# A change to a kernel

A Trainium2 kernel in raw Bass. Each change is traced through the code before it is run; then its result is given, and at the end why.

## The inputs

From the reference program:

~~~python
kernel_name = 'mk_prb_d1_jaxref_r8_91d995'
~~~

The reference program's inputs, by name, type and shape:

~~~text
L0_attn_x: float32 [2, 1024, 128]
L0_attn_qkv_w: float32 [384, 128]
L0_attn_qkv_b: float32 [384]
L0_attn_out_w: float32 [128, 128]
L0_attn_out_b: float32 [128]
L0_ffn_Wqkv: float32 [6, 128, 3072]
L0_ffn_q_scale: float32 [6, 64]
L0_ffn_k_scale: float32 [6, 64]
L0_ffn_Wo: float32 [6, 1024, 128]
L0_ffn_ln_g: float32 [6, 128]
L0_ffn_ln_b: float32 [6, 128]
L0_ffn_W1: float32 [6, 128, 682]
L0_ffn_b1: float32 [6, 682]
L0_ffn_W2: float32 [6, 341, 128]
L0_ffn_b2: float32 [6, 128]
~~~

## The kernel

This version passes the check below. Parts that the changes do not touch are left out, as marked.

~~~python
from contextlib import ExitStack
import concourse.bass as bass
from concourse import mybir
F32 = mybir.dt.float32
BF16 = mybir.dt.bfloat16
I32 = mybir.dt.int32
ALU = mybir.AluOpType
ACT = mybir.ActivationFunctionType
AX = mybir.AxisListType
ds = bass.ds
P = 128
BANK = 512
EPS = 1e-5
B, T = 2, 1024
TOK = B * T
TILES = TOK // P
HEADS, HD = 16, 8
K_TOP = int(0.7 * T)
FILL = -10000.0
GROUPS = B * HEADS
QT = T // P
HALF = QT // 2
KBLK = T // P
UNITS = GROUPS * QT
SC = 2.0 ** -40
EXP_SCALE = HD ** -0.5 / SC
# ... lines 27 to 29 left out
LANE = 32
# ... lines 31 to 35 left out
class Steps:
    def __init__(self, eng, sem, base=0):
        self.eng, self.sem, self.base, self.n = eng, sem, base, 0
    def did(self, ins):
        self.n += 1
        ins.then_inc(self.sem, 1)
    def wait(self):
        self.eng.wait_ge(self.sem, self.base + self.n)
def front(nc, ctx, A, M):
    sem = lambda n: ctx.enter_context(nc.semaphore(n))
    ps = M["ps"]
    with ExitStack() as own:
# ... lines 48 to 89 left out
        s_r = sem("front_rests")
# ... lines 91 to 97 left out
        with nc.Block() as block:
# ... lines 99 to 218 left out
            def _(act):
# ... lines 220 to 226 left out
                for g in range(G):
                    act.wait_ge(s_qk, 2 * g + 2)
                    nc.scalar.activation(col(M["q_t"], g), bank(g), ACT.Identity, bias=bqs[:], scale=SC).then_inc(s_qke, 1)
                    nc.scalar.activation(col(M["k_t"], g), bank(4 + g), ACT.Identity, bias=bk[:],
                                         accum_out=k_sum[:, g // 2, g % 2:g % 2 + 1]).then_inc(s_qke, 1)
# ... lines 232 to 251 left out
def topk_attention(nc, ctx, M):
    ps = M["ps"]
# ... lines 254 to 264 left out
    s_pv = sem("products_ready")
# ... lines 266 to 272 left out
    with ExitStack() as own:
        sb = lambda n, s, d=F32: own.enter_context(nc.sbuf_tensor(n, s, d))
# ... lines 275 to 277 left out
        S = sb("scores", [P, 2, QT, T])
        drop = sb("drops", [P, QT, T], BF16)
        Y = sb("near", [P, 2, T], I32)
        ET = sb("exps_t_a", [P, 2, KBLK, P])
# ... lines 282 to 296 left out
        below = sb("below", [P, GROUPS, QT], I32)
        top8 = sb("top8", [P, GROUPS, QT, 8])
        kth = sb("kth", [P, GROUPS, QT])
# ... lines 300 to 302 left out
        bad, nxt = S[:, 0, 0, 0:UNITS], S[:, 0, 0, UNITS:2 * UNITS]
        rden = S[:, 0, 1, 0:UNITS].rearrange("p (t h) -> p t h", h=HEADS)
# ... lines 305 to 314 stand in the diff
            for j in tiles:
                i = QT * n + j
                if i >= 2:
                    pe.wait_ge(s_ev, i - 1)
                for h in range(2):
                    mm = nc.tensor.matmul(ps[:, BANK * (2 * (j % 2) + h):BANK * (2 * (j % 2) + h + 1)],
                                          qs[:, n % SLOTS, P * j:P * (j + 1)],
                                          ks[:, n % SLOTS, BANK * h:BANK * (h + 1)], start=True, stop=True)
                mm.then_inc(s_sc, 1)
        def masked_t(pe, n, j):
            i = QT * n + j
            pe.wait_ge(s_mk, i + 1)
            for h in range(2):
                if i >= 1:
                    pe.wait_ge(s_ex, 2 * i + h - 1)
                for c in range(4 * h, 4 * h + 4):
# ... lines 331 to 333 left out
                    mm = nc.tensor.matmul(out, drop[:, j, P * c:P * (c + 1)], M["minus_i"][:], start=False, stop=True)
                mm.then_inc(s_st, 1)
        def pv(pe, n, j):
# ... lines 337 to 343 left out
            for c in range(KBLK):
                lane = LANE * (c % 4)
                mm = nc.tensor.matmul(ps[lane:lane + LANE, o:o + P], M["vh"][:, n % 2, c, :], ET[:, j % 2, c, :],
                                      start=(c < 4), stop=(c >= 4))
            mm.then_inc(s_pv, 1)
        def lane_sums(pe, n, half):
            pe.wait_ge(s_po, 2 * n + half + 1)
            for q in range(4):
                o = BANK * (6 + half) + 16 * q
                mm = nc.tensor.matmul(ps[:, o:o + HD + 1], part[:, half, P * q:P * (q + 1)], M["lanes"][:],
                                      start=True, stop=True)
            mm.then_inc(s_pt, 1)
        def pe_period(pe, n):
            for what, j in PE_PLAN:
                if what == SCORES and within(n + 2):
                    scores(pe, n + 2, (j,))
                elif what == MASKED and within(n - 1):
# ... lines 361 to 368 stand in the diff
                act.wait_ge(s_th, 3 * n + k)
            for j in tiles:
# ... lines 371 to 378 left out
                nc.scalar.activation(junk_a[:, j % 2, :], S[:, g, j, :], ACT.Sign, bias=at,
                                     accum_out=cnt[:, g, k, j:j + 1]).then_inc(s_ct, 1)
# ... lines 381 to 385 left out
        def exps(act, n, j):
            i = QT * n + j
            if i >= 2:
                act.wait_ge(s_pv, i - 1)
            for h in range(2):
                act.wait_ge(s_st, 2 * i + h + 1)
                nc.scalar.activation(ET[:, j % 2, 4 * h:4 * h + 4, :], ps[:, BANK * (4 + h):BANK * (5 + h)], ACT.Exp,
                                     scale=EXP_SCALE).then_inc(s_ex, 1)
        def products_out(act, n, half):
            act.wait_ge(s_pv, QT * n + 4 * half + 4)
# ... lines 396 to 403 stand in the diff
                tiles = tuple(range(done[what], done[what] + m))
                done[what] += m
                if what in (ONE, TWO, THREE) and within(n + 1):
                    count(act, n + 1, what, tiles)
                elif what == DIST and within(n + 1):
                    distances(act, n + 1, tiles)
                elif what == EXP and within(n - 1):
# ... lines 411 to 414 left out
        def evacuate(dve, n, j):
# ... lines 416 to 418 left out
            V.tensor_scalar(S[:, n % 2, j, :], ps[:, 2 * BANK * (j % 2):2 * BANK * (j % 2 + 1)], 1.0, None,
                            ALU.mult, ALU.max, accum_out=mx[:, n, j:j + 1]).then_inc(s_ev, 1)
# ... lines 421 to 450 left out
        def exact_count(dve, n):
            g = n % 2
            for j in range(QT):
# ... lines 454 to 458 left out
                V.tensor_scalar(junk_d[:, j % 4, :], S[:, g, j, :], 0.0, None, ALU.is_ge, ALU.add,
                                accum_out=num[:, g, j:j + 1]).then_inc(s_num, 1)
# ... lines 461 to 539 left out
        def marks(dve, st):
# ... lines 541 to 567 left out
            for b in range(B):
                half = slice(UNITS // B * b, UNITS // B * (b + 1))
# ... lines 570 to 572 left out
        def normalise(dve, st):
# ... lines 574 to 579 left out
            for b in range(B):
                half = slice(QT * b, QT * (b + 1))
# ... lines 582 to 584 left out
        with nc.Block() as block:
            @block.gpsimd
            def _(pool):
                def v_head(n):
                    if n >= 2:
                        pool.wait_ge(s_pv, QT * (n - 1))
# ... lines 591 to 596 left out
            def _(sp):
# ... lines 598 to 608 left out
                            sp.dma_start(ks[row:row + HD, n % SLOTS, :], M["k_parts"][head, k, tokens]).then_inc(ready, 16)
                for n in range(GROUPS):
# ... lines 611 to 617 stand in the diff
                for n in range(-2, GROUPS + 1):
                    act_period(act, n)
            @block.vector
            def _(dve):
                st = Steps(dve, s_v)
                for n in range(-2, GROUPS + 2):
                    dve_period(dve, st, n)
                normalise(dve, st)
def repair(nc, M):
    ps = M["ps"]
    V = nc.vector
# ... lines 629 to 631 left out
    with ExitStack() as own:
        sb = lambda n, s, d=F32: own.enter_context(nc.sbuf_tensor(n, s, d))
# ... lines 634 to 636 left out
        before, before_f = sb("marks_before", [1, UNITS], I32), sb("marks_before_f", [1, UNITS])
        qr, vr = sb("q_unit", [P, P]), sb("v_unit", [P, KBLK, HD + 1])
        S, W, X, E = (sb(n, [P, T]) for n in ("r_scores", "r_left", "r_sparse", "r_exps"))
# ... lines 640 to 648 left out
        s_e = sem("r_exps_ready")
        s_t = sem("r_turned")
        s_te = sem("r_turned_out")
        s_pv = sem("r_products")
# ... lines 653 to 664 left out
                        eng.sem_inc(M["passed"], 1)
                    eng.sem_inc(M["passed"], 1)
            with eng.Else():
                eng.sem_inc(M["passed"], 1)
            eng.sem_inc(M["passed"], 1)
# ... lines 670 to 733 left out
                        dve.sem_inc(M["passed"], 1)
# ... lines 735 to 741 left out
                        dve.sem_inc(M["passed"], 1)
                        V.max(t8[:], W[:]).then_inc(s_d, 1)
                        dve.wait_ge(s_d, DVE_STEPS * k + 2 * i + 3)
                        dve.sem_inc(M["passed"], 1)
# ... lines 746 to 780 left out
BH, BD = 16, 64
INNER = BH * BD
WIN = 32
PAIRS = BH // 2
# ... lines 785 to 787 left out
MASKED = -1e30
# ... lines 789 to 791 left out
def local_transformer(nc, ctx, A, M):
    ps = M["ps"]
    sem = lambda n: ctx.enter_context(nc.semaphore(n))
    xa, xb = M["xa"], M["xb"]
    V = nc.vector
    with ExitStack() as own:
        sb = lambda n, s, d=F32: own.enter_context(nc.sbuf_tensor(n, s, d))
# ... lines 799 to 804 left out
        scales = sb("qk_scales", [P, 4, BD])
        V_SLOTS = 4
        rot = sb("rotary", [P, 4, QT, BD])
        rot_l = sb("rotary_scaled", [P, 4, QT, BD])
        mask = sb("masks", [P, QT, 2 * WIN])
        unseen = sb("masks_added", [P, QT, 2 * WIN], BF16)
# ... lines 811 to 819 stand in the diff
        vt = sb("v_tok", [P, V_SLOTS, 2, 512])
        v2 = sb("v_windows", [P, 2, 4, 512])
        inside = sb("has_window_before", [P, QT])
        rq = sb("rnorm_q_scaled", [P, 2, BH])
        less = sb("less_max", [P, BH])
        pe_ = sb("exps_b", [P, BH, 2 * WIN])
        pt = sb("exps_t", [P, PAIRS, P])
        cn = sb("ctx_b", [P, PAIRS, 2, BD])
        ct = sb("ctx_bt", [P, PAIRS, P])
        mxb, sumb, rsum = (sb(n, [P, BH]) for n in ("max_b", "sum_b", "rsum_b"))
# ... lines 830 to 842 left out
        s_q = sem("b_qk_projected")
        s_v = sem("b_v_projected")
        s_sq = sem("b_squared")
        s_qn = sem("b_qk_normed")
        s_r = sem("b_q_rotated")
        s_sin = sem("b_k_sin_ready")
        s_rk = sem("b_k_rotated")
        s_f = sem("b_ring_filled")
        s_c = sem("b_ring_emptied")
# ... lines 852 to 854 left out
        s_un = sem("b_masks_added_ready")
        s_e = sem("b_exps")
        s_v2 = (sem("b_v_windows_ready_even"), sem("b_v_windows_ready_odd"))
        s_pv = sem("b_pv")
        s_co = sem("b_ctx")
        s_y = sem("b_out_projected")
        s_yo = sem("b_attention_added")
        s_1 = sem("b_dve_norm_steps")
# ... lines 863 to 874 left out
        s_ge = sem("b_gelu")
        s_h = sem("b_hidden")
        s_o = sem("b_mlp_out")
# ... lines 878 to 880 left out
        CREDIT = 12
        V2_CREDIT = 768
# ... lines 883 to 889 stand in the diff
        def steady(table, step, what, t):
            return table[what, t] if isinstance(t, int) else table[what, 5] + step * (t - 5)
        def emptied(l, what, t, i):
            return 160 * l + steady(PLACE, 10, what, t) + i + 1 + CREDIT
# ... lines 894 to 900 stand in the diff
        def periods(eng, l, prologue, period, epilogue):
# ... lines 902 to 912 stand in the diff
        LATE = G - 1
        norm_bank = lambda g: cols(ps, g if g < LATE else 4)
        def within(t):
            return not isinstance(t, int) or 0 <= t < TILES
        with nc.Block() as block:
            @block.sync
            def _(sp):
# ... lines 920 to 926 stand in the diff
                    sp.dma_start(w_qkv[:], A["b_wqkv"][ds(l, 1)].rearrange("l p n -> (l p) n")).then_inc(s_wq, 16)
                    sp.dma_start(scales[:], A["b_scales"][ds(l, 1)].rearrange("l p a d -> (l p) a d")).then_inc(s_sc, 16)
                def weights_out(l):
                    sp.dma_start(w_o[:], A["b_wo"][ds(l, 1)].rearrange("l p c n -> (l p) c n")).then_inc(s_wo, 16)
                def weights_mlp(l):
                    for t, a in ((w1, "b_w1"), (w2, "b_w2"), (b1, "b_b1"), (vecs, "b_vecs")):
                        src = A[a][ds(l, 1)]
                        src = src.rearrange("l p c n -> (l p) c n") if a == "b_w2" else src.rearrange("l p n -> (l p) n")
                        sp.dma_start(t[:], src).then_inc(s_wf, 16)
                def v_windows(l, t1, p):
                    n = TILES * l + t1
                    sp.wait_ge(s_pv, n + 1)
                    sp.sem_inc(M["passed"], 1)
                    sp.wait_ge(s_c, emptied(l, V_, t1, 1))
                    for par in range(2):
                        for w in range(4):
# ... lines 943 to 946 left out
                            sp.dma_start(v2[lo + WIN:lo + 2 * WIN, p, w:w + 1, :], src).then_inc(s_v2[p], 16)
                            sp.dma_start(v2[lo:lo + WIN, p, w:w + 1, :], old).then_inc(s_v2[p], 16)
# ... lines 949 to 955 left out
                def period(l, t, p):
                    if within(t + 2):
                        v_windows(l, t + 2, p)
                def section(l):
                    periods(sp, l, prologue, period, lambda l: None)
                    sp.sem_inc(M["passed"], 1)
                    nxt = (l + 1) % DEPTH
                    sp.wait_ge(s_v, 4 + 2 * TILES * (l + 1))
                    sp.sem_inc(M["passed"], 1)
                    sp.wait_ge(s_rot, 4 * (l + 1))
                    sp.sem_inc(M["passed"], 1)
                    weights_attention(nxt)
                    sp.wait_ge(s_y, TILES * (l + 1))
                    sp.sem_inc(M["passed"], 1)
                    weights_out(nxt)
                    sp.wait_ge(s_fo, G + G * (l + 1))
                    sp.sem_inc(M["passed"], 1)
# ... lines 973 to 979 left out
            def _(pool):
# ... lines 981 to 985 left out
                def rotated_k(l, t1):
                    n = TILES * l + t1
                    pool.wait_ge(s_qn, 2 * n + 4)
# ... lines 989 to 1002 stand in the diff
                def period(l, t, p):
                    if within(t + 2):
                        rotated_k(l, t + 2)
                def section(l):
                    pool.wait_ge(s_sc, 16 * (l + 1))
                    pool.wait_ge(s_yo, TILES * l + 1)
                    for i in range(4):
                        nc.gpsimd.tensor_tensor(rot_l[:, i], rot[:, i], scales[:, ds(i, 1), :].to_broadcast([P, QT, BD]),
# ... lines 1011 to 1014 left out
                    for g in range(G):
# ... lines 1016 to 1018 left out
                        pool.sem_inc(M["passed"], 1)
                        nc.gpsimd.tensor_scalar(cols(xs, g), cols(xc, g), vecs[:, 0:1], vecs[:, 1:2],
                                                ALU.mult, ALU.add).then_inc(s_xn, 1)
                layers(pool, section)
            @block.tensor
# ... lines 1024 to 1040 stand in the diff
                                         start=True, stop=True).then_inc(s_v, 1)
                def turn(l, t, kind, src, halves=(0, 1)):
                    for i in halves:
                        free(l, kind, t, i)
# ... lines 1045 to 1056 stand in the diff
                        at = BANK * (6 + h % 2) + 64 * (h // 2)
                        for w in range(4):
                            mm = nc.tensor.matmul(ps[WIN * w:WIN * (w + 1), at:at + 64], left(half, h // 2, w),
                                                  right(half, h // 2, w), start=start, stop=True,
                                                  skip_group_check=not start)
                    return mm
                def scores(l, t, p):
# ... lines 1064 to 1066 left out
                    for r in range(2):
                        nc.tensor.matmul(ps[:, BANK * (6 + r):BANK * (7 + r)], ident_b[:],
                                         unseen[:, ds(t % QT, 1), :].to_broadcast([P, PAIRS, 2 * WIN]),
                                         start=True, stop=False, skip_group_check=True)
                    pe.wait_ge(s_c, emptied(l, TK_, t, 1))
# ... lines 1072 to 1095 stand in the diff
                    mm.then_inc(s_y, 1)
                def mean(l, g):
                    pe.wait_ge(s_x, 2 * G * l + 2 * g + 2)
                    nc.tensor.matmul(norm_bank(g), M["mean_w"][:], cols(xs, g), start=True, stop=True).then_inc(s_mean, 1)
                def variance(l, g):
# ... lines 1101 to 1122 stand in the diff
                            mean(l, g)
# ... lines 1124 to 1143 stand in the diff
                    periods(pe, l, prologue, period, epilogue)
                    pe.wait_ge(s_wf, 64 * (l + 1))
                    pe.wait_ge(s_sd, G * l + LATE)
# ... lines 1147 to 1155 left out
                def up(l, g):
                    pe.wait_ge(s_xn, G * l + g + 1)
                    for c, (o, m) in enumerate(CH):
                        pe.wait_ge(s_ge, 3 * (G * l + g) + c + 1)
                        nc.tensor.matmul(ps[0:m, BANK * (1 + c):BANK * (2 + c)], w1[:, DI + o:DI + o + m], cols(xs, g),
                                         start=True, stop=True).then_inc(s_g, 1)
                        pe.wait_ge(s_h, 3 * (G * l + g) + c + 1)
                        nc.tensor.matmul(ps[0:m, BANK * (5 + c):BANK * (6 + c)], w1[:, o:o + m], cols(xs, g),
                                         start=True, stop=True).then_inc(s_a, 1)
                def down(l, g):
                    pe.wait_ge(s_fo, G + G * l + g)
                    for c, (o, m) in enumerate(CH):
                        pe.wait_ge(s_h, 3 + 3 * (G * l + g) + c + 1)
                        mm = nc.tensor.matmul(ps[:, 0:BANK], w2[0:m, c, :], hid[0:m, g % 2, c, :],
                                              start=(c == 0), stop=(c == 2))
                    mm.then_inc(s_o, 1)
                layers(pe, section)
            @block.scalar
            def _(act):
                def stage(l, t1, p1):
                    n = TILES * l + t1
                    b, at = tile_at(t1)
                    act.wait_ge(s_v, 2 * n + 2)
                    for lo, sh in ((0, 1), (64, 0)):
                        src = xa[lo:lo + 64, ds(b, 1), ds(at + sh, P)].rearrange("p b t -> p (b t)")
                        nc.scalar.copy(xst[lo:lo + 64, p1, :], src).then_inc(s_xst, 1)
                def halo(l, t, p):
                    n = TILES * l + t
                    act.wait_ge(s_s, n + 1)
                    if isinstance(t, int) and t == 0:
                        act.wait_ge(s_c, 160 * l + CREDIT)
                    else:
                        act.wait_ge(s_c, emptied(l, TK_, t - 1, 1))
                    act.sem_inc(M["passed"], 1)
                    nc.scalar.activation(k_t[:, p, :, 0:WIN], k_t[:, 1 - p, :, P:P + WIN], ACT.Identity,
                                         scale=inside[:, ds(t % QT, 1)]).then_inc(s_halo, 1)
                def out_of_ring(i, dst):
                    nc.scalar.activation(dst, ring(i), ACT.Identity).then_inc(s_c, 1)
                def squares(l, t, i):
                    n = TILES * l + t
                    if i == 0 and not (isinstance(t, int) and t == 0):
                        act.wait_ge(s_1, N_STEPS * n - N_STEPS + 4)
                        act.sem_inc(M["passed"], 1)
                    act.wait_ge(s_q, 2 * n + i + 1)
                    nc.scalar.activation(sq[:, BH * i:BH * (i + 1), :], ps[:, 2 * BANK * i:2 * BANK * (i + 1)],
                                         ACT.Square).then_inc(s_sq, 1)
                def v_out(l, t, p, halves=(0, 1)):
                    n = TILES * l + t
                    act.wait_ge(s_v2[p], 128 * (n - p) - 256 + V2_CREDIT)
                    act.wait_ge(s_v2[1 - p], 128 * (n + p) - 256 + V2_CREDIT)
                    for i in halves:
                        act.wait_ge(s_v, 4 + 2 * n + i + 1)
                        out_of_ring(i, vt[:, ds(t % V_SLOTS, 1), i, :])
                def turned_out(l, t, what, dst, halves=(0, 1)):
                    for i in halves:
                        act.wait_ge(s_f, filled(l, what, t, i))
                        out_of_ring(i, dst(slice(4 * i, 4 * i + 4)))
                def exps(l, t, p):
                    act.wait_ge(s_sub, TILES * l + t + 1)
                    act.sem_inc(M["passed"], 1)
# ... lines 1216 to 1255 stand in the diff
                def epilogue(l):
                    turned_out(l, TILES - 1, CT_, lambda c: ct[:, c, :])
                def section(l):
                    act.wait_ge(s_fo, G * (l + 1))
                    periods(act, l, prologue, period, epilogue)
# ... lines 1261 to 1268 left out
                def shifted(l, g):
                    b, at = g * BANK // T, g * BANK % T
                    act.wait_ge(s_yo, TILES * l + 4 * g + 5)
# ... lines 1272 to 1280 left out
                def gelus(l, g):
                    for c, (o, m) in enumerate(CH):
                        act.wait_ge(s_g, 3 * (G * l + g) + c + 1)
                        act.wait_ge(s_h, 3 * (G * l + g) + c + 1)
                        nc.scalar.activation(gel[0:m, c, :], ps[0:m, BANK * (1 + c):BANK * (2 + c)], ACT.Gelu,
                                             bias=b1[0:m, 3 + c:4 + c]).then_inc(s_ge, 1)
                act.wait_ge(s_const, 3)
                act.wait_ge(s_un, 4)
                layers(act, section)
            @block.vector
            def _(dve):
                def norms(l, t1, p1):
# ... lines 1293 to 1297 left out
                    st.wait()
                    st.did(V.tensor_scalar(ss[:], ss[:], 1e-24, None, ALU.max))
                    st.wait()
                    st.did(V.tensor_scalar(yr[:].bitcast(I32), ss[:].bitcast(I32), -0.5, RSQRT_BITS, ALU.mult, ALU.add))
                    st.did(V.tensor_scalar(a_half[:], ss[:], -0.5, None, ALU.mult))
                    st.wait()
                    for _ in range(3):
                        st.did(V.tensor_tensor(tr[:], yr[:], yr[:], ALU.mult))
                        st.wait()
                        st.did(V.tensor_tensor(tr[:], tr[:], a_half[:], ALU.mult))
                        st.wait()
                        st.did(V.scalar_tensor_tensor(out=yr[:], in0=tr[:], scalar=1.5, in1=yr[:], op0=ALU.add, op1=ALU.mult))
                        st.wait()
                    st.did(V.tensor_scalar(rq[:, p1, :], yr[:, 0:BH], QK_SCALE, None, ALU.mult))
                    assert st.n == N_STEPS, st.n
                def normed_k(l, t1):
                    n = TILES * l + t1
# ... lines 1315 to 1344 stand in the diff
                    st.wait()
                    V.scalar_tensor_tensor(out=less[:], in0=mxb[:], scalar=-1.0, in1=rq[:, p, :],
                                           op0=ALU.mult, op1=ALU.mult).then_inc(s_sub, 1)
                def row_sums(l, t):
# ... lines 1349 to 1355 stand in the diff
                    dve.wait_ge(s_2, S_STEPS * (n + 1))
                    dve.wait_ge(s_pv, 2 + n + 1)
                    for r in range(2):
                        ins = V.tensor_tensor(
                            cn[:, :, r, :], ps[:, BANK * (6 + r):BANK * (7 + r)].rearrange("p (c e) -> p c e", e=BD),
                            rsum[:].rearrange("p (c r) -> p r c", r=2)[:, r, :].unsqueeze(2).to_broadcast([P, PAIRS, BD]),
                            ALU.mult)
                    ins.then_inc(s_co, 1)
                def added(l, t):
                    n = TILES * l + t
                    b, at = tile_at(t)
                    dve.wait_ge(s_y, n + 1)
                    x = lambda s: s[:, ds(b, 1), ds(at + 1, P)].rearrange("p b t -> p (b t)")
# ... lines 1369 to 1394 stand in the diff
                def section(l):
                    dve.wait_ge(s_rot, 4 * (l + 1))
                    periods(dve, l, prologue, period, epilogue)
# ... lines 1398 to 1415 left out
                def hidden(l, g):
                    dve.wait_ge(s_o, G * l + g + 1)
                    for c, (o, m) in enumerate(CH):
                        dve.wait_ge(s_ge, 3 + 3 * (G * l + g) + c + 1)
                        dve.wait_ge(s_a, 3 * (G * l + g) + c + 1)
                        V.scalar_tensor_tensor(out=hid[0:m, g % 2, c, :], in0=ps[0:m, BANK * (5 + c):BANK * (6 + c)],
                                               scalar=b1[0:m, c:c + 1], in1=gel[0:m, c, :],
                                               op0=ALU.add, op1=ALU.mult).then_inc(s_h, 1)
# ... lines 1424 to 1435 left out
def join(nc, A, M, out):
    ps = M["ps"]
    V = nc.vector
    with ExitStack() as own:
        sb = lambda n, s: own.enter_context(nc.sbuf_tensor(n, s, F32))
        sem = lambda n: own.enter_context(nc.semaphore(n))
        x0, w, bias = sb("x_again", [P, TOK]), sb("w_out_a", [P, P]), sb("b_out_a", [P, 1])
        ct, y = sb("ctx_a_t", [P, TOK]), sb("y", [P, TOK])
        s_ld, s_t, s_te, s_y, s_1, s_out = (sem(n) for n in (
            "join_loads", "join_turned", "join_turned_out", "join_projected", "join_added", "join_stores"))
        col = lambda t, g: t[:, BANK * g:BANK * (g + 1)]
        with nc.Block() as block:
# ... lines 1448 to 1456 left out
            def _(pe):
                for g in range(G):
                    for t in range(4 * g, 4 * g + 4):
                        mm = nc.tensor.transpose(ps[:, P * t:P * (t + 1)], M["ctx"][:, t, :], M["ident"][:])
# ... lines 1461 to 1481 left out
def build(nc, A, out):
    with ExitStack() as ctx:
        sb = lambda n, s, d=F32: ctx.enter_context(nc.sbuf_tensor(n, s, d))
        M = {
            "ps": ctx.enter_context(nc.psum_tensor("ps", [P, 8 * BANK], F32)),
# ... lines 1487 to 1489 left out
        M["passed"] = ctx.enter_context(nc.semaphore("waits_passed"))
        with ExitStack() as own:
# ... lines 1492 to 1496 left out
            with ExitStack() as early:
                se = lambda n, s, d=F32: early.enter_context(nc.sbuf_tensor(n, s, d))
                M.update({
# ... lines 1500 to 1502 left out
                    "parts": early.enter_context(nc.semaphore("parts_ready")),
# ... lines 1504 to 1515 left out
    half = np.arange(0, BD, 2, dtype=f)
# ... lines 1517 to 1521 left out
    scale = (base[None, :] ** power[:, None]).astype(f)
# ... lines 1523 to 1572 left out
~~~

## The check

Each version is built for the chip and then run in the instruction-level simulator with its race detector on. The run must end, and the outputs must be finite and agree with the reference within bounds. A version can fail by a data race, a semaphore race, a deadlock, NaN or inf, wrong values, a read of memory that it has not written, or a refusal by the build. The simulator fills memory that was never written with NaN and refuses most reads of bytes that still belong to an earlier tile. The race detector takes semaphore waits and drains, with what follows from them, as order. Queue order serves between TensorE's matmuls and transposes, except in the row-tile case below; on another engine it does not order a compute instruction's write after an earlier compute instruction's read, whatever the distance. It also counts as data races, when nothing orders them, two engines on one PSUM bank and 32-partition quadrant, reads included; two matmuls from different row tiles of one tiling mode into one bank and quadrant; and two Pool instructions in which different Q7 cores both read or both write the same 16 partitions, the cores being counted from each operand's start partition. A wait on an engine's compute instruction covers its earlier compute instructions. Most reads of SBUF or PSUM bytes last written under another tensor's name are refused, padding included.

## Change 1, to the kernel above

~~~diff
--- before.py
+++ after.py
@@ -305,10 +305,10 @@
         V = nc.vector
         within = lambda n: 0 <= n < GROUPS
         SCORES, MASKED, WITH_V, SUMS = range(4)
-        PE_PLAN = ((MASKED, 0), (SCORES, 0), (SCORES, 1), (MASKED, 1), (WITH_V, 0), (MASKED, 2), (WITH_V, 1), (MASKED, 3),
-                   (WITH_V, 2), (MASKED, 4), (WITH_V, 3), (SUMS, 0), (SCORES, 2), (SCORES, 3), (MASKED, 5), (WITH_V, 4),
+        PE_PLAN = ((MASKED, 0), (SUMS, 1), (SCORES, 0), (SCORES, 1), (MASKED, 1), (WITH_V, 0), (MASKED, 2), (WITH_V, 1), (MASKED, 3),
+                   (WITH_V, 2), (MASKED, 4), (WITH_V, 3), (SCORES, 2), (SUMS, 0), (SCORES, 3), (MASKED, 5), (WITH_V, 4),
                    (SCORES, 4), (MASKED, 6), (WITH_V, 5), (SCORES, 5), (SCORES, 6), (MASKED, 7), (WITH_V, 6),
-                   (SCORES, 7), (WITH_V, 7), (SUMS, 1))
+                   (SCORES, 7), (WITH_V, 7))
         def scores(pe, n, tiles):
             if tiles[0] == 0:
                 pe.wait_ge(s_qk[n % SLOTS], 32 * SPLIT * SPLIT * (n // SLOTS + 1))
@@ -361,8 +361,8 @@
                     masked_t(pe, n - 1, j)
                 elif what == WITH_V and within(n - 1):
                     pv(pe, n - 1, j)
-                elif what == SUMS and within(n - 1):
-                    lane_sums(pe, n - 1, j)
+                elif what == SUMS and within(n - 1 - j):
+                    lane_sums(pe, n - 1 - j, j)
         def count(act, n, k, tiles):
             b, h, g = n // HEADS, n % HEADS, n % 2
             if k > 0 and tiles[0] == 0:
@@ -396,8 +396,8 @@
             nc.scalar.activation(part[:, half, :], ps[:, BANK * (6 + half):BANK * (7 + half)],
                                  ACT.Identity).then_inc(s_po, 1)
         ONE, TWO, THREE, DIST, EXP, OUT = range(6)
-        PLAN = ((ONE, 6), (EXP, 1), (ONE, 2), (EXP, 1), (TWO, 6), (EXP, 1), (TWO, 2), (EXP, 1), (OUT, 1), (THREE, 6),
-                (EXP, 1), (THREE, 2), (EXP, 1), (DIST, 3), (EXP, 1), (DIST, 3), (EXP, 1), (DIST, 2), (OUT, 1))
+        PLAN = ((ONE, 6), (EXP, 1), (ONE, 2), (EXP, 1), (TWO, 6), (EXP, 1), (TWO, 2), (EXP, 1), (THREE, 3), (OUT, 1),
+                (THREE, 3), (EXP, 1), (THREE, 2), (EXP, 1), (DIST, 3), (EXP, 1), (DIST, 3), (EXP, 1), (DIST, 2), (OUT, 1))
         def act_period(act, n):
             done = [0] * 6
             for what, m in PLAN:
@@ -611,7 +611,7 @@
                     stacks(n)
             @block.tensor
             def _(pe):
-                for n in range(-2, GROUPS + 1):
+                for n in range(-2, GROUPS + 2):
                     pe_period(pe, n)
             @block.scalar
             def _(act):
@@ -811,9 +811,11 @@
         ident_b = sb("ident_bf16", [P, P], BF16)
         xst = sb("x_tile", [P, 2, P])
         sq = sb("squares", [P, 2 * BH, BD])
-        qk = sb("qk_normed", [P, 2 * BH, BD])
-        rc = sb("qk_cos", [P, 2 * BH, BD])
-        rs = sb("qk_sin", [P, 2 * BH, BD])
+        kn = sb("k_normed", [P, BH, BD])
+        rc = sb("k_cos", [P, BH, BD])
+        rs = sb("k_sin", [P, BH, BD])
+        rq_cos, rq_sin = sb("q_cos", [P, BH, BD]), sb("q_sin", [P, BH, BD])
+        q_rot = sb("q_rotated", [P, 2, BH, BD])
         ss, a_half, yr, tr = (sb(n, [P, 2 * BH]) for n in ("sum_sq", "neg_half", "rnorm", "newton"))
         q_t = sb("q_tt", [P, PAIRS, P])
         k_t = sb("k_tt", [P, 2, PAIRS, WIN + P])
@@ -883,7 +885,7 @@
         V_, CT_, PT_, TQ_, TK_ = "v", "ctx turned", "probs turned", "q turned", "k turned"
         USES = [(V_, 0), (V_, 1), (TQ_, 0), (TK_, 0)]
         for n_ in range(TILES + 1):
-            in_period = ((CT_, n_ - 1), (V_, n_ + 2), (PT_, n_), (TQ_, n_ + 1), (TK_, n_ + 1))
+            in_period = ((CT_, n_ - 1), (PT_, n_), (TQ_, n_ + 1), (TK_, n_ + 1), (V_, n_ + 2))
             USES += [(what, t) for what, t in in_period if 0 <= t < TILES]
         PLACE = {use: 2 * i for i, use in enumerate(USES)}
         FILLS = {use: 2 * i for i, use in enumerate(u for u in USES if u[0] != V_)}
@@ -894,7 +896,7 @@
         def filled(l, what, t, i):
             return 8 * TILES * l + steady(FILLS, 8, what, t) + i + 1 + 2
         H2 = BD // 2
-        N_STEPS, S_STEPS = 3 + 13 + 1, 2
+        N_STEPS, S_STEPS = 3 + 13 + 1, 3
         def layers(eng, section):
             with eng.Fori(0, DEPTH) as l:
                 section(l)
@@ -902,11 +904,11 @@
             prologue(l)
             period(l, 0, 0)
             period(l, 1, 1)
-            with eng.Fori(0, TILES // 2 - 2) as i:
+            with eng.Fori(0, TILES // 2 - 3) as i:
                 period(l, 2 * i + 2, 0)
                 period(l, 2 * i + 3, 1)
-            period(l, TILES - 2, 0)
-            period(l, TILES - 1, 1)
+            for t in range(TILES - 4, TILES):
+                period(l, t, t % 2)
             epilogue(l)
         cols = lambda t, g: t[:, BANK * g:BANK * (g + 1)]
         EARLY = range(G - 1)
@@ -920,7 +922,7 @@
                 sp.dma_start(rot[:], A["b_rot"]).then_inc(s_fix, 16)
                 sp.dma_start(mask[:], A["b_mask"]).then_inc(s_fix, 16)
                 for s, k in ((s_v, 4), (s_qn, 2), (s_c, CREDIT), (s_yo, 1), (s_co, 1), (s_fo, G), (s_s, 2),
-                             (s_f, 2), (s_pv, 2), (s_h, 3), (s_ge, 3), (s_o, 2), (s_e, 1),
+                             (s_f, 2), (s_pv, 2), (s_h, 3), (s_ge, 3), (s_o, 2), (s_e, 2),
                              (s_v2[0], V2_CREDIT), (s_v2[1], V2_CREDIT)):
                     sp.sem_inc(s, k)
                 def weights_attention(l):
@@ -989,14 +991,14 @@
                     if not (isinstance(t1, int) and t1 == 0):
                         pool.wait_ge(s_rk, n)
                         pool.wait_ge(s_f, filled(l, TK_, t1 - 1, 1))
-                    nc.gpsimd.tensor_tensor(rc[:, BH:, :], qk[:, BH:, :],
+                    nc.gpsimd.tensor_tensor(rc[:], kn[:],
                                             rot_l[:, 2, ds(t1 % QT, 1), :].to_broadcast([P, BH, BD]), ALU.mult).then_inc(s_sin, 1)
                     for a in range(2):
                         nc.gpsimd.tensor_tensor(
-                            rs[:, BH:, H2 * a:H2 * (a + 1)], qk[:, BH:, H2 * (1 - a):H2 * (2 - a)],
+                            rs[:, :, H2 * a:H2 * (a + 1)], kn[:, :, H2 * (1 - a):H2 * (2 - a)],
                             rot_l[:, 3, ds(t1 % QT, 1), H2 * a:H2 * (a + 1)].to_broadcast([P, BH, H2]), ALU.mult).then_inc(s_sin, 1)
                     pool.wait_ge(s_sin, 3 * n + 3)
-                    nc.gpsimd.tensor_tensor(rs[:, BH:, :], rs[:, BH:, :], rc[:, BH:, :], ALU.add).then_inc(s_rk, 1)
+                    nc.gpsimd.tensor_tensor(rs[:], rs[:], rc[:], ALU.add).then_inc(s_rk, 1)
                 def prologue(l):
                     rotated_k(l, 0)
                     rotated_k(l, 1)
@@ -1024,17 +1026,15 @@
             def _(pe):
                 def free(l, what, t, i):
                     pe.wait_ge(s_c, emptied(l, what, t, i) - 2)
-                def project(l, t1, p1, between=lambda i: None):
+                def project(l, t1, p1, which):
                     n = TILES * l + t1
                     pe.wait_ge(s_xst, 2 * n + 2)
-                    for i in range(4):
-                        if i % 2 == 0:
-                            pe.wait_ge(s_qn, 2 * n + i // 2 + 1)
+                    pe.wait_ge(s_qn, 2 * n + which + 1)
+                    for i in (2 * which, 2 * which + 1):
                         mm = nc.tensor.matmul(ps[:, BANK * i:BANK * (i + 1)], xst[:, p1, :],
                                               w_qkv[:, BANK * i:BANK * (i + 1)], start=True, stop=True)
-                        if i % 2:
-                            mm.then_inc(s_q, 1)
-                            between(i // 2)
+                    mm.then_inc(s_q, 1)
+                def project_v(l, t1, p1):
                     for i in range(2):
                         free(l, V_, t1, i)
                         nc.tensor.matmul(ring(i), xst[:, p1, :], w_qkv[:, QK + BANK * i:QK + BANK * (i + 1)],
@@ -1045,12 +1045,19 @@
                         for c in range(4):
                             mm = nc.tensor.transpose(ring(i)[:, P * c:P * (c + 1)], src(4 * i + c), M["ident"][:])
                         mm.then_inc(s_f, 1)
-                def turn_q(l, t):
+                def turn_q(l, t, p):
                     pe.wait_ge(s_r, TILES * l + t + 1)
-                    turn(l, t, TQ_, lambda c: rs[:, 2 * c:2 * c + 2, :])
-                def turn_k(l, t, halves=(0, 1)):
+                    turn(l, t, TQ_, lambda c: q_rot[:, p, 2 * c:2 * c + 2, :])
+                def turn_k(l, t):
                     pe.wait_ge(s_rk, TILES * l + t + 1)
-                    turn(l, t, TK_, lambda c: rs[:, BH + 2 * c:BH + 2 * c + 2, :], halves)
+                    turn(l, t, TK_, lambda c: rs[:, 2 * c:2 * c + 2, :])
+                def turn_probs(l, t):
+                    if within(t - 1):
+                        pe.wait_ge(s_yo, TILES * l + t + 1)
+                    for i in range(2):
+                        pe.wait_ge(s_e, 2 + 2 * (TILES * l + t) + i + 1)
+                        pe.sem_inc(M["passed"], 1)
+                        turn(l, t, PT_, lambda c: pe_[:, 2 * c:2 * c + 2, :], (i,))
                 def windows(left, right, heads=range(BH), start=True):
                     for h in heads:
                         half = slice(64 * (h % 2), 64 * (h % 2) + 64)
@@ -1072,24 +1079,21 @@
                     pe.sem_inc(M["passed"], 1)
                     windows(lambda half, c, w: q_t[half, c, WIN * w:WIN * (w + 1)],
                             lambda half, c, w: k_t[half, p, c, WIN * w:WIN * (w + 2)], start=False).then_inc(s_s, 1)
-                def probs_v(l, t, p, *between):
+                def probs_v(l, t, p):
                     n = TILES * l + t
                     pe.wait_ge(s_v2[p], 128 * (n - p) + 256 + V2_CREDIT)
-                    pe.wait_ge(s_c, emptied(l, PT_, t, 1))
-                    pe.sem_inc(M["passed"], 1)
-                    cuts = (0, BH // 2, 3 * BH // 4, BH) if between else (0, BH)
-                    for i in range(len(cuts) - 1):
+                    for i in range(2):
+                        pe.wait_ge(s_c, emptied(l, PT_, t, i))
+                        pe.sem_inc(M["passed"], 1)
                         mm = windows(lambda half, c, w: pt[half, c, WIN * w:WIN * (w + 1)],
-                                     lambda half, c, w: v2[half, p, w, 64 * c:64 * (c + 1)], range(cuts[i], cuts[i + 1]))
-                        if i < len(between):
-                            between[i]()
+                                     lambda half, c, w: v2[half, p, w, 64 * c:64 * (c + 1)],
+                                     range(BH // 2 * i, BH // 2 * (i + 1)))
                     mm.then_inc(s_pv, 1)
                 def turn_ctx(l, t, halves=(0, 1)):
                     pe.wait_ge(s_co, TILES * l + t + 2)
                     turn(l, t, CT_, lambda c: cn[:, c, :, :], halves)
-                def project_out(l, t, last):
+                def project_out(l, t):
                     pe.wait_ge(s_c, emptied(l, CT_, t, 1))
-                    pe.wait_ge(s_c, emptied(l, *last, 0))
                     for c in range(PAIRS):
                         mm = nc.tensor.matmul(ring(0)[:, 0:P], w_o[:, c, :], ct[:, c, :],
                                               start=(c == 0), stop=(c == PAIRS - 1))
@@ -1101,22 +1105,22 @@
                     pe.wait_ge(s_xq, G * l + g + 1)
                     nc.tensor.matmul(norm_bank(g), M["mean_w"][:], cols(xq, g), start=True, stop=True).then_inc(s_var, 1)
                 def prologue(l):
-                    project(l, 0, 0)
-                    project(l, 1, 1)
-                    turn_q(l, 0)
+                    for t in range(2):
+                        project(l, t, t, 0)
+                        project(l, t, t, 1)
+                        project_v(l, t, t)
+                    turn_q(l, 0, 0)
                     turn_k(l, 0)
+                    project(l, 2, 0, 0)
+                    project(l, 2, 0, 1)
                 def period(l, t, p):
                     scores(l, t, p)
-                    def ctx_half(i):
-                        if within(t - 1):
-                            if i == 0:
-                                pe.wait_ge(s_yo, TILES * l + t)
-                            turn_ctx(l, t - 1, (i,))
-                    if within(t + 2):
-                        project(l, t + 2, p, ctx_half)
-                    else:
-                        ctx_half(0)
-                        ctx_half(1)
+                    if within(t - 1):
+                        pe.wait_ge(s_yo, TILES * l + t)
+                        turn_ctx(l, t - 1)
+                        project_out(l, t - 1)
+                    if within(t + 3):
+                        project(l, t + 3, 1 - p, 0)
                     if isinstance(t, int) and t == TILES - 2:
                         pe.wait_ge(s_qn, 2 * TILES * (l + 1) + 2)
                         for g in EARLY:
@@ -1124,20 +1128,19 @@
                     if isinstance(t, int) and t == TILES - 1:
                         for g in EARLY:
                             variance(l, g)
-                    pe.wait_ge(s_e, TILES * l + t + 2)
-                    turn(l, t, PT_, lambda c: pe_[:, 2 * c:2 * c + 2, :])
+                    turn_probs(l, t)
+                    probs_v(l, t, p)
                     if within(t + 1):
-                        turn_q(l, t + 1)
-                        probs_v(l, t, p, lambda: turn_k(l, t + 1, (0,)), lambda: turn_k(l, t + 1, (1,)))
-                    else:
-                        probs_v(l, t, p)
-                    if within(t - 1):
-                        project_out(l, t - 1, (TK_, t + 1) if within(t + 1) else (PT_, t))
+                        turn_q(l, t + 1, 1 - p)
+                        turn_k(l, t + 1)
+                    if within(t + 2):
+                        project_v(l, t + 2, p)
+                    if within(t + 3):
+                        project(l, t + 3, 1 - p, 1)
                 def epilogue(l):
                     pe.wait_ge(s_yo, TILES * (l + 1))
                     turn_ctx(l, TILES - 1)
-                    project_out(l, TILES - 1, (CT_, TILES - 1))
-                pe.wait_ge(s_un, 2)
+                    project_out(l, TILES - 1)
                 def section(l):
                     pe.wait_ge(s_wq, 16 * (l + 1))
                     pe.wait_ge(s_wo, 16 * (l + 1))
@@ -1216,40 +1219,43 @@
                     for h in range(BH):
                         at = BANK * (6 + h % 2) + 2 * WIN * (h // 2)
                         ins = nc.scalar.activation(pe_[:, h, :], ps[:, at:at + 2 * WIN], ACT.Exp, bias=less[:, h:h + 1],
-                                                   scale=rq[:, p, h:h + 1], accum_out=sumb[:, h:h + 1])
-                    ins.then_inc(s_e, 1)
+                                                   scale=rq[:, p, h:h + 1])
+                        if h % (BH // 2) == BH // 2 - 1:
+                            ins.then_inc(s_e, 1)
                 def qk_out(l, t, p):
                     turned_out(l, t, TQ_, lambda c: q_t[:, c, :])
                     turned_out(l, t, TK_, lambda c: k_t[:, p, c, WIN:])
                 def prologue(l):
                     halo(l, 0, 0)
+                    stage(l, 0, 0)
+                    stage(l, 1, 1)
                     for t in range(2):
-                        stage(l, t, t)
                         squares(l, t, 0)
                         squares(l, t, 1)
                         v_out(l, t, t)
+                    stage(l, 2, 0)
                     qk_out(l, 0, 0)
+                    squares(l, 2, 0)
                 def period(l, t, p):
+                    if within(t + 2):
+                        squares(l, t + 2, 1)
                     if within(t + 1):
                         halo(l, t + 1, 1 - p)
-                    if within(t + 2):
-                        stage(l, t + 2, p)
+                    if within(t + 3):
+                        stage(l, t + 3, 1 - p)
                     if isinstance(t, int) and t == TILES - 2:
                         for g in EARLY:
                             shifted(l, g)
                     if within(t - 1):
-                        turned_out(l, t - 1, CT_, lambda c: ct[:, c, :], (0,))
-                    if within(t + 2):
-                        squares(l, t + 2, 0)
+                        turned_out(l, t - 1, CT_, lambda c: ct[:, c, :])
                     exps(l, t, p)
-                    if within(t - 1):
-                        turned_out(l, t - 1, CT_, lambda c: ct[:, c, :], (1,))
-                    if within(t + 2):
-                        squares(l, t + 2, 1)
-                        v_out(l, t + 2, p)
                     turned_out(l, t, PT_, lambda c: pt[:, c, :])
+                    if within(t + 3):
+                        squares(l, t + 3, 0)
                     if within(t + 1):
                         qk_out(l, t + 1, 1 - p)
+                    if within(t + 2):
+                        v_out(l, t + 2, p)
                     if not within(t + 2):
                         for g in EARLY:
                             (squared if t == TILES - 2 else deviation)(l, g)
@@ -1315,30 +1321,30 @@
                     if not (isinstance(t1, int) and t1 == 0):
                         dve.wait_ge(s_rk, n)
                     dve.wait_ge(s_1, N_STEPS * n + 16)
-                    V.tensor_tensor(qk[:, BH:, :], ps[:, 2 * BANK:4 * BANK].rearrange("p (h e) -> p h e", e=BD),
+                    V.tensor_tensor(kn[:], ps[:, 2 * BANK:4 * BANK].rearrange("p (h e) -> p h e", e=BD),
                                     yr[:, BH:].unsqueeze(2).to_broadcast([P, BH, BD]), ALU.mult).then_inc(s_qn, 1)
-                def rotated_q(l, t1):
+                def rotated_q(l, t1, p1):
                     n = TILES * l + t1
                     st = Steps(dve, s_1, N_STEPS * n)
                     q = ps[:, 0:2 * BANK].rearrange("p (h e) -> p h e", e=BD)
                     dve.wait_ge(s_sq, 2 * n + 1)
-                    st.did(V.tensor_tensor(rc[:, 0:BH, :], q, rot_l[:, 0, ds(t1 % QT, 1), :].to_broadcast([P, BH, BD]),
-                                           ALU.mult))
-                    if not (isinstance(t1, int) and t1 == 0):
-                        dve.wait_ge(s_f, filled(l, TQ_, t1 - 1, 1))
+                    st.did(V.tensor_tensor(rq_cos[:], q, rot_l[:, 0, ds(t1 % QT, 1), :].to_broadcast([P, BH, BD]), ALU.mult))
                     for a in range(2):
                         st.did(V.tensor_tensor(
-                            rs[:, 0:BH, H2 * a:H2 * (a + 1)], q[:, :, H2 * (1 - a):H2 * (2 - a)],
+                            rq_sin[:, :, H2 * a:H2 * (a + 1)], q[:, :, H2 * (1 - a):H2 * (2 - a)],
                             rot_l[:, 1, ds(t1 % QT, 1), H2 * a:H2 * (a + 1)].to_broadcast([P, BH, H2]), ALU.mult))
                     st.wait()
                     dve.sem_inc(s_qn, 1)
-                    V.tensor_tensor(rs[:, 0:BH, :], rs[:, 0:BH, :], rc[:, 0:BH, :], ALU.add).then_inc(s_r, 1)
+                    if not (isinstance(t1, int) and t1 < 2):
+                        dve.wait_ge(s_f, filled(l, TQ_, t1 - 2, 1))
+                        dve.sem_inc(M["passed"], 1)
+                    V.tensor_tensor(q_rot[:, p1, :, :], rq_sin[:], rq_cos[:], ALU.add).then_inc(s_r, 1)
                 def row_max(l, t, p):
                     n = TILES * l + t
                     st = Steps(dve, s_2, S_STEPS * n)
                     by_bank = lambda v: v.rearrange("p (c r) -> p r c", r=2)
                     dve.wait_ge(s_s, 2 + n + 1)
-                    dve.wait_ge(s_e, n + 1)
+                    dve.wait_ge(s_e, 2 * n + 2)
                     st.did(V.tensor_reduce(by_bank(mxb[:]),
                                            ps[:, BANK * 6:BANK * 8].rearrange("p (r c e) -> p r c e", r=2, e=2 * WIN),
                                            AX.X, ALU.max))
@@ -1349,7 +1355,9 @@
                     n = TILES * l + t
                     st = Steps(dve, s_2, S_STEPS * n)
                     st.n = 1
-                    dve.wait_ge(s_e, n + 2)
+                    dve.wait_ge(s_e, 2 * n + 4)
+                    st.did(V.tensor_reduce(sumb[:], pe_[:], AX.X, ALU.add))
+                    st.wait()
                     st.did(V.reciprocal(rsum[:], sumb[:]))
                 def context(l, t):
                     n = TILES * l + t
@@ -1369,26 +1377,25 @@
                     V.tensor_tensor(x(xb), x(xa), ring(0)[:, 0:P], ALU.add).then_inc(s_yo, 1)
                 def prologue(l):
                     for t in range(2):
-                        rotated_q(l, t)
+                        rotated_q(l, t, t)
                         norms(l, t, t)
                         normed_k(l, t)
                 def period(l, t, p):
                     row_max(l, t, p)
                     if within(t + 2):
-                        rotated_q(l, t + 2)
-                    row_sums(l, t)
+                        rotated_q(l, t + 2, p)
+                    if within(t - 1):
+                        added(l, t - 1)
                     if within(t + 2):
                         norms(l, t + 2, p)
+                        normed_k(l, t + 2)
                     elif t == TILES - 2:
                         for g in EARLY:
                             centred(l, g)
                     else:
                         rstd(l, 0)
+                    row_sums(l, t)
                     context(l, t)
-                    if within(t + 2):
-                        normed_k(l, t + 2)
-                    if within(t - 1):
-                        added(l, t - 1)
                 def epilogue(l):
                     rstd(l, 1)
                     added(l, TILES - 1)
~~~

### Trace

1. The hunks, in order.
- PE_PLAN: SUMS 1 moves to after MASKED 0 of the next period; SUMS 0 moves behind SCORES 2. Group index is `n - 1 - j`. ACT PLAN: OUT 0 sits inside THREE. The PE range grows to GROUPS + 2. Touches banks 6 and 7, `part`, `s_po`, `s_pt`.
- `qk`, `rc`, `rs` shrink to k-only `kn`, `rc`, `rs`; `rq_cos`, `rq_sin`, `q_rot` are new.
- USES puts V last; S_STEPS becomes 3; the loop is two tiles shorter; `s_e` seeds at 2.
- Pool uses the new k names.
- PE: `project` splits into q, k and v parts, q/k one tile earlier; `turn_probs` by halves; `project_out` moves; the `s_un` wait goes.
- ACT: `exps` drops `accum_out` and increments `s_e` per half; squares and stage move ahead by one tile.
- DVE: `sumb` by a reduce; `added`, `norms` and `normed_k` now come before `row_sums`.

2. Does the moved SUMS 1 skip or repeat a group? At n=1, `within(n - 1 - j)` gives group 0. At n=33 it gives group 31, while the MASKED, SCORES and WITH_V guards are false. `s_po` is asked for 2n+2, then 2n+3, in rising order. `part[:, 1]` is rewritten only after `s_pv >= 8n + 8`, raised by a later PE instruction than the previous sums. The indices agree.

3. Can SUMS 0 or SUMS 1 stall? SUMS 0 now waits for three THREE counts, which need `s_th` from DVE, with SCORES 3 still to issue behind it. The DVE plan, and the waits in `pv`, are in lines left out, so no cycle is shown here.

4. Ring order. PE issues CT(t-1), PT(t), TQ(t+1), TK(t+1), V(t+2), and the prologue V0, V1, TQ0, TK0, which is USES. There are 80 uses, so 160 releases per layer. Dynamic t is 2..11; V reaches 13, CT starts at 1, so the step of 10 holds. ACT empties in the same order. `project_out` waits for CT(t-1) half 1, which covers all earlier ring reads, and `turn_probs` waits `s_yo` for t+1 (seed 1, t additions), so `added(t-1)` has read bank `ring(0)`. Closed.

5. q/k banks 0 to 3. `project(t+3, 0)` waits `s_qn >= 2(t+3)+1`; with seed 2, that is `rotated_q(t+2)`, which itself waited `s_sq`. The k part waits for `normed_k(t+2)`. `s_q` increments still come q, k per tile. Squares half 0 of t+3 waits for the first norms step of t+2, so `sq` is free. Ordered.

6. `xst`. `stage(t+3)` waits `s_v >= 2t+8`; seed 4 means `project_v(t+1)` is done, the last reader of slot 1-p. PE meets that in period t-1, so no cycle arises.

7. `s_un`: PE no longer waits. ACT waits `s_un >= 4` before `layers`, and every `project` waits `s_xst` from ACT's stage, so the order carries over to `scores`.

8. `q_rot`, `kn`. `rotated_q` for t1 >= 2 waits for the turn of t1-2, the last reader of that slot; `norms` waits on later DVE steps, which cover the add's read of `rq_cos`. `normed_k` waits `s_rk >= n`. `q_rot` and `kn` are written before their first reads (`s_r`, `s_qn`). Space grows 24 KiB to 28 KiB; the total cannot be formed.

9. `s_e`. `row_max(t)` wants 2n+2, meaning `exps(t-1)` complete; `row_sums` wants 2n+4, both halves of t. `s_2` steps are 1, then 2 and 3, equal to `S_STEPS * (n + 1)` in `context`. `pe_` is rewritten only after `s_sub` of t+1, which follows the reduce on DVE, and after ACT itself awaited the probability turns. Sound.

10. What did the old DVE order protect? `row_sums(t)`, with its `s_e` wait for `exps(t)`, stood before `norms(t + 2, p)`. `norms` ends in `V.tensor_scalar(rq[:, p1, :], yr[:, 0:BH], QK_SCALE, ...)`. `rq` has two slots, so tile t+2 writes the slot of tile t. `exps(t, p)` on ACT reads `scale=rq[:, p, h:h + 1]` for sixteen heads.

11. Trip t=0. DVE: `row_max(0)` increments `s_sub` and releases `exps(0)`. Then `rotated_q(2, 0)` waits `s_sq >= 5`, raised by `squares(2, 0)` at the end of ACT's prologue. `added` is skipped. `norms(2, 0)` reduces `sq`, whose k half comes from `squares(2, 1)`, the first item of ACT's period 0 and therefore before `exps(0)`. Its chain then waits only on its own `s_1` and writes `rq[:, 0]`. ACT may still be at any head of `exps(0)`; between them it has `halo(1)` and `stage(3)`. The `s_e` wait comes only later, in `row_sums(0)`.

12. Does another wait order it in a middle trip, t=6? `added(5)` waits `s_y` from `project_out(5)`, whose deepest ACT wait is the emptying of CT(5), issued before `exps(6)`. `rotated_q(8)` waits for turn_q(6), done in PE period 5. `normed_k` waits `s_rk`, but after the `rq` write. Lines 1293 to 1297, the head of `norms`, are left out; the printed order needs only the squares there, and no printed wait reaches `exps(6)`. At t=13, the last with t+2 inside, it is the same.

13. Could distance in time serve? The Trainium skill's overview says that engines run in parallel and synchronise only through semaphores, so a chain of thirteen DVE steps is no order. The write to `rq` against ACT's reads stands unordered.

14. Ranking: the stall of step 3 is only possible and rests on unseen lines. The `rq` overwrite occurs from the first period of the local transformer and depends on no schedule for a happens-before detector. The forecast is a data race on `rq`, DVE's write for tile t+2 against ACT's exponentials of tile t.

Verdict before the run: it fails with a data race (chance of passing: 8 in 100).

### Result

The version failed with a data race.

~~~text
RaceCondition: Single-core race (core 0)
WRITE(rnorm_q_scaled) without proper synchronization with prior op READ(rnorm_q_scaled) which is Activation instruction #1662, but this WRITE is only synchronized with Activation instructions through #1658.
Prior Instruction I-21565 : ACT Activation out=[dt.float32@exps_b_set:[[1024, 128], [1, 64]]] in=[dt.float32@ps_set+3072:[[4096, 128], [1, 64]], dt.float32@less_max_set:[[16, 128], [1, 1]], dt.float32@rnorm_q_scaled_set:[[32, 128], [1, 1]], 0] func=ActivationFunctionType.Exp 
Current Instruction I-22726 : DVE TensorScalarPtr wait:S[b_dve_norm_steps]>=R[DVE_tmp_22723] out=[dt.float32@rnorm_q_scaled_set:[[32, 128], [1, 16]]] in=[dt.float32@rnorm_set:[[32, 128], [1, 16]], 8] op0=AluOpType.mult reverse0=False op1=AluOpType.bypass reverse1=False apply_transpose=False is_tensor_scalar_addr=False is_scalar_tensor_tensor=False is_tensor_tensor_scan=False negate_second_output=False  update:S[b_dve_norm_steps]++1
  Fi
~~~

## Trying a fix

Steps 10 and 11 found it. ACT #1662 reads bank 6 (`ps_set+3072`) and `rq` slot 0, so it is head 0 of `exps(0)`; #1658 is `squares(2, 1)`, with `halo` and two `stage` copies between. I-22726, DVE's write in `norms(2, 0)`, waits only `b_dve_norm_steps`. The message is cut after that.

~~~diff
--- before.py
+++ after.py
@@ -1315,4 +1315,5 @@
                         st.did(V.scalar_tensor_tensor(out=yr[:], in0=tr[:], scalar=1.5, in1=yr[:], op0=ALU.add, op1=ALU.mult))
                         st.wait()
+                    dve.wait_ge(s_e, 2 * (TILES * l + t1))
                     st.did(V.tensor_scalar(rq[:, p1, :], yr[:, 0:BH], QK_SCALE, None, ALU.mult))
                     assert st.n == N_STEPS, st.n
~~~

With the seed of 2 and two increments a tile, `2 * (TILES * l + t1)` counts both halves of tile t1 - 2, the slot's last reader; for the first two tiles of layer 0 the seed suffices. `exps(t)` needs `row_max(t)`, earlier on DVE, and context turns that `added(t - 1)` already awaited, so no cycle appears. No step count or space changes. A second race behind the first, in later periods or left-out lines, is the main risk. Chance of passing: 80 in 100.

The patched version passed the check.

The run confirms that the race on `rq` is gone and that the new wait closes no cycle; the patched version was not run on a chip. The patch cures the fault: the write follows all sixteen reads. It gives up an overlap, since `normed_k` of tile t+2 now stands behind `exps(t)`. `normed_k` needs only step 16 of 17, so the write could come after it, with the same wait.

## Why change 1 failed

Before the change, `row_sums(l, t)` with `dve.wait_ge(s_e, n + 2)` stood ahead of `norms` on the same queue and so protected the slot. The deciding rule is the overview page's in the Trainium skill: engines run in parallel, only semaphores order them, and unsynchronised access to the same memory is a real hazard. A chip could use tile t+2's scale for tile t (not run).

The trace in hindsight. The forecast before the run was right. Steps 10 to 13 decided it. Two steps hold a false statement. Step 2, on SUMS 1, says "At n=1, `within(n - 1 - j)` gives group 0"; with j=1 it gives -1, so SUMS 1 first runs at n=2, for group 0. The conclusion there stands. Step 1 says that squares move ahead by one tile; only half 0 does, while `squares(l, t + 2, 1)` stays in period t, at its head, as step 11 has it. Step 3's possible stall rested on left-out lines; the patched version keeps that plan and passed, which settles it for the simulator. Step 11's claim about what `norms` reduces also rested on left-out lines, but the message agrees with it.

To carry over. When calls on one engine are reordered, list the waits inside the call that moved later, and check whether any read or write that the call used to precede, such as the write of a double-buffered slot, needed them and has no other order.
